# A change to a kernel

A Trainium2 kernel in raw Bass. Each change is traced through the code before it is run; then its result is given, and at the end why.

## The inputs

From the reference program:

~~~python
kernel_name = 'mk_xattn_seq_d4_seqx_r8_1d9a0a'
~~~

The reference program's inputs, by name, type and shape:

~~~text
x: float32 [16, 128, 256]
ctx_2048: float32 [16, 128, 256]
mask_1x1xSxS2_fc1: float32 [1, 1, 128, 128]
mask_Bx1xSxS2_ff1: float32 [16, 1, 128, 128]
L0_xattn_ln1_s: float32 [256]
L0_xattn_ln1_b: float32 [256]
L0_xattn_w_qkv: float32 [256, 768]
L0_xattn_b_qkv: float32 [768]
L0_xattn_w_ao: float32 [256, 256]
L0_xattn_b_ao: float32 [256]
L0_xattn_ln2_s: float32 [256]
L0_xattn_ln2_b: float32 [256]
L0_xattn_w_q: float32 [256, 256]
L0_xattn_b_q: float32 [256]
L0_xattn_w_kv: float32 [256, 512]
L0_xattn_b_kv: float32 [512]
L0_xattn_w_co: float32 [256, 256]
L0_xattn_b_co: float32 [256]
L0_xattn_ln3_s: float32 [256]
L0_xattn_ln3_b: float32 [256]
L0_xattn_w1: float32 [256, 1024]
L0_xattn_b1: float32 [1024]
L0_xattn_w2: float32 [1024, 256]
L0_xattn_b2: float32 [256]
L1_xattn_Wqkv0: float32 [3072, 128]
L1_xattn_Wqkv1: float32 [3072, 128]
L1_xattn_Winj0: float32 [3072, 128]
L1_xattn_Winj1: float32 [3072, 128]
L1_xattn_Wo: float32 [128, 1024]
L1_xattn_bo: float32 [128]
L1_xattn_r_w_bias: float32 [16, 64]
L2_xattn_Wq: float32 [16, 128]
L2_xattn_bq: float32 [16]
L2_xattn_Wk: float32 [16, 128]
L2_xattn_bk: float32 [16]
L2_xattn_Wv: float32 [128, 128]
L2_xattn_bv: float32 [128]
L3_xattn_theta_w: float32 [64, 128]
L3_xattn_theta_b: float32 [64]
L3_xattn_phi_w: float32 [64, 128]
L3_xattn_phi_b: float32 [64]
L3_xattn_g_w: float32 [64, 128]
L3_xattn_g_b: float32 [64]
L3_xattn_w_w: float32 [128, 64]
L3_xattn_w_b: float32 [128]
L3_xattn_bn_gamma: float32 [128]
L3_xattn_bn_beta: float32 [128]
L3_xattn_bn_mean: float32 [128]
L3_xattn_bn_var: float32 [128]
~~~

## The kernel

This version passes the check below. Parts that the changes do not touch are left out, as marked.

~~~python
from contextlib import ExitStack
import numpy as np
import concourse.bass as bass
from concourse import mybir
F32 = mybir.dt.float32
F32R = mybir.dt.float32r
ALU = mybir.AluOpType
ACT = mybir.ActivationFunctionType
AX = mybir.AxisListType
P = 128
B = 16
D = 256
G = 4
# ... lines 14 to 18 left out
H1, HD1 = 16, 64
NQ = H1 * HD1
# ... lines 21 to 23 left out
        self.sem = ctx.enter_context(nc.semaphore(name))
        self.per, self.unit, self.credit = per * unit, unit, credit
    def at(self, i, k=0):
        return self.sem, (i + 1) * self.per + (k + 1) * self.unit
class Banks:
    def __init__(self, ctx, nc, tag, names, banks):
        n = len(banks)
        assert len(names) % n == 0
        self.place = {name: (k % n, k // n) for k, name in enumerate(names)}
# ... lines 33 to 57 left out
ROWS = {n: k * D for k, n in enumerate(("bv0", "bao", "bcv", "bco", "b2", "bvpg"))}
def program(nc, x, ctx_in, ctxT, smask, cmask, cols_in, rows_in, wqkv_in, wao_in, wq_in, wkv_in, wco_in,
            w1_in, w2_in, wz_in, wi_in, wo_in, wqk2_in, wvpg_in, theta_in, ww_in, out, dbg=None, phases="ABC"):
    with ExitStack() as ctx:
        def sb(name, shape, c=ctx):
            return c.enter_context(nc.sbuf_tensor(name, shape, F32))
        psum = ctx.enter_context(nc.psum_tensor("psum", [P, 8, BANK], F32))
# ... lines 65 to 93 left out
def layer0(nc, v):
# ... lines 95 to 97 left out
    NB = 2
# ... lines 99 to 103 left out
    L_E, L_T, L_P, L_V, LEAD_K = 1, 3, 4, 5, 2
    VSTEP = P + HD0
    with ExitStack() as ctx:
        def sb(name, shape):
            return ctx.enter_context(nc.sbuf_tensor(name, shape, F32))
        def sem(name):
            return ctx.enter_context(nc.semaphore(name))
        events = []
        def event(name, per, unit=1, credit=1):
            e = Event(ctx, nc, name, per, unit, credit)
            events.append(e)
            return e
# ... lines 116 to 155 left out
        score_bank = [psum[:, j, :] for j in range(2)]
# ... lines 157 to 176 left out
        (keys_masked, scores_done, scores_mul, scores_add, max_done, exp_done, z_inv_done, probs_done, turned,
         probsT_done, pv_done) = (event(n, STEPS, credit=2) for n in (
             "keys_masked", "scores_done", "scores_mul", "scores_add", "max_done", "exp_done", "z_inv_done",
             "probs_done", "turned", "probsT_done", "pv_done"))
# ... lines 181 to 201 left out
        def pair(j, g, off):
            return j + off if 0 <= g + off < R0 else None
        def unit(j, g, s):
# ... lines 205 to 207 left out
            i = pair(j, g, -2 if a else 0)
# ... lines 209 to 212 left out
        def beside(j, g, s):
            return [(name, pair(j, g, off)) for name, off in BESIDE.get(s, []) if pair(j, g, off) is not None]
        def at(event, j, g, s):
            w = unit(j, g, s)
            return event.at(w[3], w[4]) if w else None
# ... lines 218 to 224 left out
        def _(sp):
# ... lines 226 to 253 left out
            for w, src, s in ((wkv, "wkv_in", w_kv), (wao, "wao_in", w_ao), (wq, "wq_in", w_q),
                              (wco, "wco_in", w_co), (w1, "w1_in", w_1), (w2, "w2_in", w_2)):
                sp.dma_start(w[:, :, :], v[src].rearrange("(c p) n -> p c n", p=P)).then_inc(s, 16)
# ... lines 257 to 259 left out
            for w, src, c in ((wz0_raw, "wz_in", 0), (wz1_raw, "wz_in", 1), (wi0_raw, "wi_in", 0)):
                sp.dma_start(w[:, :], v[src][c * P:(c + 1) * P, :]).then_inc(l1_weights_in, 16)
# ... lines 262 to 271 left out
        def _(pool):
# ... lines 273 to 293 left out
            def add_bias(i, k, dst, src, bias, used):
                pool.wait_ge(*ln_done[k].at(i))
                pool.wait_ge(*used)
                pool.tensor_tensor(dst[:, :, :], src[:, :, :], row(bias).unsqueeze(1).broadcast_to([P, NB, D]),
                                   ALU.add).then_inc(residual_biased[k].sem, 1)
            def mask_keys(a, i, u, ri, n):
                b, quad = divmod(u, QUAD)
                half, q = divmod(quad, 2)
# ... lines 302 to 304 left out
                pool.tensor_tensor(
                    km[:, n % RK, :].rearrange("p (h k) -> p h k", h=QUAD),
                    kT[a][:, half, b * P:(b + 1) * P].unsqueeze(1).broadcast_to([P, QUAD, P]),
                    head_rows[:, QUAD * q:QUAD * q + QUAD].unsqueeze(2).broadcast_to([P, QUAD, P]),
                    ALU.mult).then_inc(keys_masked.sem, 1)
            def norm(ri, n):
                pool.wait_ge(*z_inv_done.at(ri, n))
                p = ring_e[:, n % RE, :].rearrange("p (h k) -> p h k", h=QUAD)
                pool.tensor_tensor(p, p, z_inv[:, n % RE, :].unsqueeze(2).broadcast_to([P, QUAD, P]), ALU.mult)\
                    .then_inc(probs_done.sem, 1)
            def body(j, g):
                i0, i1, i2, i3 = (pair(j, g, -k) for k in range(4))
                for s in range(STEPS):
                    if unit(j, g, s + LEAD_K):
                        mask_keys(*unit(j, g, s + LEAD_K))
                    if unit(j, g, s - L_E):
                        norm(*unit(j, g, s - L_E)[3:])
# ... lines 322 to 337 left out
        def _(pe):
# ... lines 339 to 344 left out
            def norm_turn(i, k):
                name = f"T{k}"
                pe.wait_ge(*ln_done[k].at(i))
                ps = bank(name, i)
                for c in range(2):
                    for b in range(NB):
                        last = nc.tensor.transpose(ps[:, c * TOK + b * P:c * TOK + (b + 1) * P],
                                                   ln[k][:, b, c * P:(c + 1) * P], ident[:, :])
                full(name, last)
            def features_out(i, name, w, at, src):
                ps = bank(name, i)
                for m in range(2):
                    for c in range(2):
                        last = nc.tensor.matmul(ps[:, m * TOK:(m + 1) * TOK], w[:, c, at + m * P:at + (m + 1) * P],
                                                src[:, c, :], start=c == 0, stop=c == 1)
                full(name, last)
            def tokens_out(i, name, w, at, src, chunks, batches):
                ps = bank(name, i)
                for n, b in enumerate(batches):
                    for c in range(chunks):
                        last = nc.tensor.matmul(ps[:, n * D:(n + 1) * D], src[:, c, b * P:(b + 1) * P],
# ... lines 366 to 399 left out
            def scores(a, i, u, ri, n):
# ... lines 401 to 405 left out
                nc.tensor.matmul(score_bank[n % 2], qT[a][:, quad // 2, b * P:(b + 1) * P],
                                 km[:, n % RK, :], start=True, stop=True).then_inc(scores_done.sem, 1)
            def turn(ri, n):
                pe.wait_ge(*probs_done.at(ri, n))
# ... lines 410 to 414 left out
            def times_v(a, i, u, ri, n):
                b, quad = divmod(u, QUAD)
                half, q = divmod(quad, 2)
# ... lines 418 to 422 left out
                for h in range(QUAD):
                    j = QUAD * q + h
                    last = nc.tensor.matmul(pv_bank[:, 0:P], vm[a][:, b, half, j * P:(j + 1) * P],
# ... lines 426 to 451 left out
        def _(act):
            def affine(i, name, dst, bias, scale):
                banks = banks_of(name)
                act.wait_ge(*banks.full(name, i))
                for m in range(2):
                    last = nc.scalar.activation(dst[:, m, :], banks.psum(name)[:, m * TOK:(m + 1) * TOK],
                                                ACT.Identity, bias=bias[:, m:m + 1],
                                                scale=scale if isinstance(scale, float) else scale[:, m:m + 1])
                last.then_inc(banks.reads(name), 1)
            def hidden(i, f):
                act.wait_ge(*post.full(f"f{f}", i))
                act.wait_ge(*h_gate.at(i, f - 2))
                for dst, func, m in ((ring_h, ACT.Identity, 0), (ring_h, ACT.Identity, 1),
# ... lines 465 to 469 left out
            def gate(i, f):
                act.wait_ge(*h_arg.at(i, f))
                t = ring_g[:, f % 2, :]
                nc.scalar.activation(t, t, ACT.Tanh, scale=0.7978845608028654).then_inc(h_tanh.sem, 1)
            def work(name, i, j, g):
                scale = HD0 ** -0.5
# ... lines 476 to 479 left out
                elif name in ("q", "cq"):
                    wait_unit(act, scores_done, j, g, -1 if name == "q" else U - 1)
                    a = int(name == "cq")
                    affine(i, name, qT[a], bq_scaled[:, 2 * a:2 * a + 2], scale)
# ... lines 484 to 506 left out
            def body(j, g):
                for s in range(STEPS):
                    if unit(j, g, s - L_E):
                        exponentials(*unit(j, g, s - L_E)[3:])
# ... lines 511 to 524 left out
        def _(dve):
            def statistics(i, k, src):
                for b in range(NB):
                    last = nc.vector.bn_stats(stats[:, k, b, :], src[:, b, :])
# ... lines 529 to 534 left out
            def normalise(i, k, src, turned_before):
                dve.wait_ge(*rstd_done[k].at(i))
                dve.wait_ge(*turned_before)
                for b in range(NB):
                    last = nc.vector.tensor_scalar(ln[k][:, b, :], src[:, b, :], mean_var[:, k, b, 0:1],
                                                   rstd[:, k, b:b + 1], ALU.subtract, ALU.mult)
# ... lines 541 to 551 left out
            def add_product(i, name, dst, src, k):
# ... lines 553 to 556 left out
                nc.vector.tensor_tensor(dst[:, :, :].rearrange("p b d -> p (b d)"), banks.psum(name),
                                        src[:, :, :].rearrange("p b d -> p (b d)"), ALU.add)\
# ... lines 559 to 561 left out
            def polynomial(i, f):
                t, h = ring_g[:, f % 2, :], ring_h[:, f % 2, :]
                dve.wait_ge(*post.out(f"f{f}", i))
                nc.vector.tensor_scalar(t, t, 0.044715, 1.0, ALU.mult, ALU.add).then_inc(h_poly.sem, 1)
                dve.wait_ge(*h_poly.at(i, f))
                nc.vector.tensor_tensor(t, t, h, ALU.mult).then_inc(h_arg.sem, 1)
            def gated(i, f):
# ... lines 569 to 571 left out
                nc.vector.scalar_tensor_tensor(
                    out=hid[:, 2 * f:2 * f + 2, :].rearrange("p m t -> p (m t)"), in0=ring_g[:, f % 2, :],
                    scalar=1.0, in1=ring_h[:, f % 2, :], op0=ALU.add, op1=ALU.mult).then_inc(h_gate.sem, 1)
            def output(i, b):
# ... lines 576 to 579 left out
                nc.vector.scalar_tensor_tensor(out=xs[:, bass.ds(i * NB + b, 1), :].rearrange("p a d -> p (a d)"),
                                               in0=post.psum(name)[:, 0:D], scalar=0.5, in1=x_mlp[:, b, :],
                                               op0=ALU.mult, op1=ALU.add).then_inc(post.reads(name), 1)
# ... lines 583 to 595 left out
            def softmax_step(j, g, s):
                now, before = unit(j, g, s), unit(j, g, s - L_E)
                if now:
                    a, _, u, ri, n = now
                    e = ring_e[:, n % RE, :].rearrange("p (h k) -> p h k", h=QUAD)
                    mul, add = ((m[:, u // QUAD, :] if a else m[:, :]).unsqueeze(1).broadcast_to([P, QUAD, P])
# ... lines 602 to 606 left out
                    nc.vector.tensor_tensor(e, score_bank[n % 2].rearrange("p (h k) -> p h k", h=QUAD), mul,
                                            ALU.mult).then_inc(scores_mul.sem, 1)
# ... lines 609 to 618 left out
            def body(j, g):
                i0, i1, i2 = (pair(j, g, -k) for k in range(3))
                for s in range(STEPS):
# ... lines 622 to 636 left out
                    if s == 2 and g == 0:
                        dve.wait_ge(w_mask, 16)
                        nc.vector.tensor_scalar(self_add[:, :], self_mul[:, :], -1.0, 10000.0, ALU.add, ALU.mult)\
                            .then_inc(dve_consts, 1)
                        dve.wait_ge(w_consts, 32)
                        nc.vector.tensor_scalar(bq_scaled[:, 0:2], col("bq0", 0, 2), HD0 ** -0.5, None, ALU.mult)\
                            .then_inc(dve_consts, 1)
                        nc.vector.tensor_scalar(bq_scaled[:, 2:4], col("bcq", 0, 2), HD0 ** -0.5, None, ALU.mult)\
# ... lines 645 to 648 left out
                    if s == 10 and i1 is not None:
                        dve.wait_ge(*cross_mask_in.at(i1))
                        nc.vector.tensor_scalar(cross_add[:, :, :], cross_mul[:, :, :], -1.0, 10000.0,
                                                ALU.add, ALU.mult).then_inc(cross_add_made.sem, 1)
# ... lines 653 to 655 left out
def layer1(nc, v):
    (sb_, psum, xs, ident, mean_w, half_neg, col) = (v[n] for n in (
        "sb", "psum", "xs", "ident", "mean_w", "half_neg", "col"))
    (l1_weights_in, wz0_raw, wz1_raw, wi0_raw, wzl0, wzl1, wil0) = (v[n] for n in (
        "l1_weights_in", "wz0_raw", "wz1_raw", "wi0_raw", "wzl0", "wzl1", "wil0"))
    NB = 2
    R1 = B // NB
    UNITS = H1 * NB
    RE, RT = 4, 2
    L_E, L_T, L_P, L_V, L_O, L_W = 1, 2, 3, 4, 5, 1
    SCALE = HD1 ** -0.5
    with ExitStack() as ctx:
        def sb(name, shape, dt=F32):
            return ctx.enter_context(nc.sbuf_tensor(name, shape, dt))
        def sem(name):
            return ctx.enter_context(nc.semaphore(name))
        events = []
        def event(name, per, unit=1):
            e = Event(ctx, nc, "l1_" + name, per, unit)
            events.append(e)
            return e
        def place(name, shape):
            with nc.sbuf_tensor(name + "_raw", shape, F32) as raw:
                pass
            return raw, sb(name, shape, F32R)
        wi1_raw, wil1 = place("wil1", [P, 3 * NQ])
        wo_raw, wol = place("wol", [P, H1, P])
        wz = [[sb(f"wzh{c}", [P, 3 * NQ], F32R) for c in range(2)], [wzl0, wzl1]]
# ... lines 684 to 691 stand in the diff
        ub, y, ysq = (plain[:, RE * BANK + j * NB * D:RE * BANK + (j + 1) * NB * D].rearrange(
            "p (b d) -> p b d", b=NB) for j in range(3))
        pT = [sb(f"pT{p}", [P, RT, BANK], F32R) for p in ("h", "l")]
        aT = [sb(f"aT{p}", [P, RT, D], F32R) for p in ("h", "l")]
        neg_max = sb("l1_neg_max", [P, RE, 2])
        z_sum = sb("l1_z_sum", [P, RE, 2])
        z_inv = sb("l1_z_inv", [P, RE, 2])
        var_eps = sb("l1_var_eps", [P, 4])
        rstd = sb("l1_rstd", [P, 4])
        diag = ysq.rearrange("p b (h c) -> p (b h) c", h=2)
        score_bank = [psum[:, j, :] for j in range(2)]
        turn_bank = [psum[:, 2 + j, :] for j in range(2)]
        pv_bank = psum[:, 4, :]
        wo_bank = [psum[:, 7, b * D:(b + 1) * D] for b in range(NB)]
        HALF = 3 * NQ // 2
        parts = [tuple(w[:, h * HALF:(h + 1) * HALF] for w in (hi, lo, raw)) for h in range(2)
                 for hi, lo, raw in ((wz[0][0], wz[1][0], wz0_raw), (wz[0][1], wz[1][1], wz1_raw),
                                     (wi[0][0], wi[1][0], wi0_raw), (wi[0][1], wi[1][1], wi1_raw))]
        wo_parts = [tuple(w[:, g * 8:(g + 1) * 8, :].rearrange("p h o -> p (h o)") for w in (*wo, wo_raw))
                    for g in range(2)]
        wi_in, wo_in = sem("l1_wi_in"), sem("l1_wo_in")
        hi_made, lo_made, wo_hi_made, wo_lo_made = (sem(n) for n in (
            "weights_hi_made", "weights_lo_made", "wo_hi_made", "wo_lo_made"))
        names = ["q0", "k0", "v0b0", "v0b1", "q1", "k1", "q2", "k2", "v1b0", "v1b1", "q3", "k3", "mean", "var",
                 "q4", "k4", "v2b0", "v2b1", "q5", "k5", "inv0", "inv1", "q6", "k6", "v3b0", "v3b1",
                 "q7", "k7"]
        made = [n for n in names if n[0] in "qkv" and n != "var"]
        work = Banks(ctx, nc, "l1_work", names, [psum[:, 5 + j, :] for j in range(2)])
        events += work.full_ev + work.out_ev
        work_hi = event("work_hi", len(made))
        u_in = event("u_in", 1, 16)
        zu_hi = event("zu_hi", 2)
        zu_lo = event("zu_lo", 2)
        scores_done = event("scores_done", UNITS)
        max_done = event("max_done", UNITS)
        exp_done = event("exp_done", UNITS)
# ... lines 728 to 733 stand in the diff
        aT_hi = event("aT_hi", UNITS)
        aT_lo = event("aT_lo", UNITS)
        wo_done = event("wo_done", UNITS)
        y_done = event("y_done", 1)
        centred = event("centred", 1)
        squared = event("squared", 1)
        rstd_done = event("rstd_done", 1)
        diagonal = event("diagonal", 1)
        zeroed = sem("l1_zeroed")
        def unit(n):
            n %= UNITS
            return n // 4, n % 4 // 2, n % 2
        def work_at(t):
            s, r = divmod(t, 4)
            nxt = (s + 1) % 8
            if r < 2:
                return "qk"[r] + str(nxt), int(s == 7)
            return (f"v{nxt // 2}b{r - 2}", int(s == 7)) if s % 2 == 1 else (None, 0)
        T_Y, T_MEAN, T_VAR, T_INV, T_ZU = L_O, 10, 11, 18, 26
        def work_to_round(i, t, last):
            n = t - L_W
# ... lines 755 to 767 stand in the diff
            ps = work.psum(name)
            return ps if name[0] != "v" else ps.rearrange("p (c f) -> p c f", f=HD1)
        def rounds(eng, body, tail):
            body(0, first=True, last=False)
            with eng.Fori(1, R1 - 1) as i:
                body(i, first=False, last=False)
            body(R1 - 1, first=False, last=True)
            tail(R1)
        block = ctx.enter_context(nc.Block())
        @block.sync
        def _(sp):
            for e in events:
                sp.nop().then_inc(e.sem, e.per)
            def load_u(i):
                sp.dma_start(ub[:, :, :], v["ctx_in"].rearrange("b p d -> p b d")[:, bass.ds(i * NB, NB), :])\
                    .then_inc(u_in.sem, 16)
            load_u(0)
            for h in range(2):
                sp.dma_start(wi1_raw[:, h * HALF:(h + 1) * HALF],
                             v["wi_in"][P:2 * P, h * HALF:(h + 1) * HALF]).then_inc(wi_in, 16)
                sp.wait_ge(wi_in, 16 * (h + 1))
            for half in range(2):
                sp.dma_start(wo_raw[half * HD1:(half + 1) * HD1, :, :], v["wo_in"].rearrange(
                    "(h r) o -> r h o", r=HD1)).then_inc(wo_in, 16)
            with sp.Fori(1, R1) as i:
                sp.wait_ge(*zu_lo.at(i - 1, 1))
                load_u(i)
        @block.gpsimd
        def _(pool):
            def norm(i, n):
                pool.wait_ge(*z_inv_done.at(i, n))
# ... lines 799 to 804 stand in the diff
            def body(i, first, last):
# ... lines 806 to 819 stand in the diff
            rounds(pool, body, tail)
        @block.tensor
        def _(pe):
            mm = nc.tensor.matmul
            def project(i, name):
                ps = work.psum(name)
                pe.wait_ge(*work.free(name, i))
                pe.wait_ge(*zu_lo.at(i, 1))
                for c in range(2):
                    o = ps[:, c * D:(c + 1) * D]
                    for s, w in enumerate((wz, wi)):
                        for wp, xp in ((0, 0), (0, 1), (1, 0)):
                            flags = {"start": (s, wp, xp) == (0, 0, 0), "stop": (s, wp, xp) == (1, 1, 0)}
                            if name[0] in "qk":
                                at = "qk".index(name[0]) * NQ + int(name[1]) * P
                                last = mm(o, w[wp][c][:, at:at + P],
                                          zu[xp][:, s, c, :, :].rearrange("p b l -> p (b l)"), **flags)
                            else:
                                at = 2 * NQ + int(name[1]) * D
                                last = mm(o, zu[xp][:, s, c, int(name[3]), :], w[wp][c][:, at:at + D], **flags)
                last.then_inc(work.fills(name), 1)
            def scores(i, n):
                pair, h, b = unit(n)
# ... lines 843 to 853 stand in the diff
                pe.wait_ge(*pT_lo.at(i, n - 2))
                for qt in range(2):
                    for kt in range(2):
                        last = nc.tensor.transpose(turn_bank[n % 2][:, kt * D + qt * P:kt * D + (qt + 1) * P],
                                                   prob[:, n % RE, qt * D + kt * P:qt * D + (kt + 1) * P],
                                                   ident[:, :])
                last.then_inc(turned.sem, 1)
            def times_v(i, n):
                pair, h, b = unit(n)
                if n % 8 == 0:
                    pe.wait_ge(*work.out(f"v{pair // 2}b0", i))
                    pe.wait_ge(*work.out(f"v{pair // 2}b1", i))
                pe.wait_ge(*pT_lo.at(i, n))
                pe.wait_ge(*aT_lo.at(i, n - 1))
                for kt in range(2):
                    w = vs[:, pair // 2 % 2, b, kt, 2 * (pair % 2) + h, :, :].rearrange("p s f -> p (s f)")
                    for pp in range(2):
                        last = mm(pv_bank[:, 0:D], w, pT[pp][:, n % RT, kt * D:(kt + 1) * D],
                                  start=(kt, pp) == (0, 0), stop=(kt, pp) == (1, 1))
                last.then_inc(pv_done.sem, 1)
            def times_wo(i, n):
                pair, h, b = unit(n)
                head = 2 * pair + h
                pe.wait_ge(*aT_lo.at(i, n))
                if head == 0:
                    pe.wait_ge(*y_done.at(i))
                for wp, ap in ((0, 0), (0, 1), (1, 0)):
                    last = mm(wo_bank[b], wo[wp][:, head, :], aT[ap][:, n % RT, :],
                              start=(head, b, wp, ap) == (0, 0, 0, 0),
                              stop=head == H1 - 1 and (wp, ap) == (1, 0), skip_group_check=True)
                last.then_inc(wo_done.sem, 1)
            def mean(i, name):
                pe.wait_ge(*work.free(name, i))
                pe.wait_ge(*y_done.at(i))
                mm(work.psum(name), mean_w[:, :], y[:, :, :].rearrange("p b d -> p (b d)"),
                   start=True, stop=True).then_inc(work.fills(name), 1)
            def variance(i, name):
                pe.wait_ge(*work.free(name, i))
                pe.wait_ge(*squared.at(i))
                for j in range(4):
                    last = mm(work.psum(name)[:, j:j + 1], ysq[:, j // 2, j % 2 * P:(j % 2 + 1) * P],
                              mean_w[:, 0:1], start=True, stop=True)
                last.then_inc(work.fills(name), 1)
            def spread(i, name, b):
                pe.wait_ge(*work.free(name, i))
                pe.wait_ge(*diagonal.at(i))
                for j in range(2):
                    last = mm(work.psum(name)[:, j * P:(j + 1) * P], mean_w[:, :],
# ... lines 902 to 906 left out
                    if t >= L_V or not first:
                        times_v(i, t - L_V)
                    if first and t == L_O:
                        pe.wait_ge(wo_lo_made, len(wo_parts))
                    if t >= L_O or not first:
                        times_wo(i, t - L_O)
                    name, ahead = work_at(t)
                    if name and not (last and ahead):
                        project(i + ahead, name)
                    if t == T_MEAN:
                        mean(i, "mean")
                    if t in (T_INV, T_INV + 1):
                        spread(i, f"inv{t - T_INV}", t - T_INV)
                    if t >= L_T or not first:
                        turn(i, t - L_T)
                    if t == T_VAR:
                        variance(i, "var")
            def tail(i):
                for t in range(L_O):
                    if t < L_V:
                        times_v(i, t - L_V)
                    times_wo(i, t - L_O)
                    if t < L_T:
                        turn(i, t - L_T)
                mean(i, "q0")
# ... lines 932 to 938 stand in the diff
            rounds(pe, body, tail)
        @block.scalar
        def _(act):
            def exponentials(i, n):
                act.wait_ge(*max_done.at(i, n))
                act.wait_ge(*turned.at(i, n - RE))
                for qt in range(2):
                    last = nc.scalar.activation(prob[:, n % RE, qt * D:(qt + 1) * D],
                                                score_bank[n % 2][:, qt * D:(qt + 1) * D], ACT.Exp,
                                                bias=neg_max[:, n % RE, qt:qt + 1],
                                                accum_out=z_sum[:, n % RE, qt:qt + 1])
                last.then_inc(exp_done.sem, 1)
            def round_probs(i, n):
                act.wait_ge(*turned.at(i, n))
                act.wait_ge(*pv_done.at(i, n - RT))
                nc.scalar.copy(pT[0][:, n % RT, :], turn_bank[n % 2]).then_inc(pT_hi.sem, 1)
            def round_heads(i, n):
                act.wait_ge(*pv_done.at(i, n))
                act.wait_ge(*wo_done.at(i, n - RT))
                nc.scalar.copy(aT[0][:, n % RT, :], pv_bank[:, 0:D]).then_inc(aT_hi.sem, 1)
            def round_work(i, name):
                act.wait_ge(*work.full(name, i))
                tile, ps = tile_of(name), work_psum(name)
                if name[0] == "q":
                    for h in range(2):
                        at = slice(h * HD1, (h + 1) * HD1)
# ... lines 965 to 971 stand in the diff
            def round_z(i):
                if not isinstance(i, int) or i > 0:
                    act.wait_ge(*work.full("k7", i - 1))
                nc.scalar.copy(zu[0][:, 0, :, :, :], xs[:, bass.ds(i * NB, NB), :].rearrange(
                    "p b (c l) -> p c b l", c=2)).then_inc(zu_hi.sem, 1)
            def round_u(i):
                act.wait_ge(*u_in.at(i))
                nc.scalar.copy(zu[0][:, 1, :, :, :], ub[:, :, :].rearrange("p b (c l) -> p c b l", c=2))\
                    .then_inc(zu_hi.sem, 1)
            def body(i, first, last):
                for t in range(UNITS):
                    if t >= L_E or not first:
                        exponentials(i, t - L_E)
                    if t >= L_P or not first:
                        round_probs(i, t - L_P)
                    name, r = work_to_round(i, t, last)
                    if name and (t >= L_W or not first):
                        round_work(r, name)
                    if t >= L_V or not first:
                        round_heads(i, t - L_V)
                    if t == T_ZU and not last:
                        round_z(i + 1)
                    if t == T_ZU + 1 and not last:
                        round_u(i + 1)
            def tail(i):
                for t in range(L_V):
                    if t < L_E:
                        exponentials(i, t - L_E)
                    if t < L_P:
                        round_probs(i, t - L_P)
                    round_heads(i, t - L_V)
            round_z(0)
            act.wait_ge(l1_weights_in, 48)
            for n, (hi, lo, raw) in enumerate(parts):
                if n % 4 == 3:
                    act.wait_ge(wi_in, 16 * (n // 4 + 1))
# ... lines 1008 to 1014 stand in the diff
                    act.wait_ge(wo_in, 32)
                    for hi, lo, raw in wo_parts:
                        nc.scalar.copy(hi, raw).then_inc(wo_hi_made, 1)
            rounds(act, body, tail)
        @block.vector
        def _(dve):
            def maxima(i, n):
                dve.wait_ge(*scores_done.at(i, n))
                dve.wait_ge(*exp_done.at(i, n - RE))
                nc.vector.tensor_reduce(neg_max[:, n % RE, :], score_bank[n % 2].rearrange("p (t c) -> p t c", t=2),
                                        AX.X, ALU.max, negate=True).then_inc(max_done.sem, 1)
            def inverse_sums(i, n):
                dve.wait_ge(*exp_done.at(i, n))
                dve.wait_ge(*probs_done.at(i, n - RE))
                nc.vector.reciprocal(z_inv[:, n % RE, :], z_sum[:, n % RE, :]).then_inc(z_inv_done.sem, 1)
            def rest_probs(i, n):
                dve.wait_ge(*pT_hi.at(i, n))
                nc.vector.tensor_tensor(pT[1][:, n % RT, :], turn_bank[n % 2], pT[0][:, n % RT, :].bitcast(F32),
                                        ALU.subtract).then_inc(pT_lo.sem, 1)
            def rest_heads(i, n):
                dve.wait_ge(*aT_hi.at(i, n))
                nc.vector.tensor_tensor(aT[1][:, n % RT, :], pv_bank[:, 0:D], aT[0][:, n % RT, :].bitcast(F32),
                                        ALU.subtract).then_inc(aT_lo.sem, 1)
            def rest_work(i, name):
                dve.wait_ge(*work_hi.at(i, made.index(name)))
                tile, ps = tile_of(name), work_psum(name)
                if name[0] == "q":
                    for h in range(2):
                        at = slice(h * HD1, (h + 1) * HD1)
                        hi, lo = tile[h]
                        last = nc.vector.scalar_tensor_tensor(
# ... lines 1046 to 1053 stand in the diff
            def rest_z(i):
                dve.wait_ge(*zu_hi.at(i, 0))
                z = xs[:, bass.ds(i * NB, NB), :].rearrange("p b (c l) -> p c b l", c=2)
                nc.vector.tensor_tensor(zu[1][:, 0, :, :, :], z, zu[0][:, 0, :, :, :].bitcast(F32), ALU.subtract)\
                    .then_inc(zu_lo.sem, 1)
            def rest_u(i):
                dve.wait_ge(*zu_hi.at(i, 1))
                nc.vector.tensor_tensor(zu[1][:, 1, :, :, :], ub[:, :, :].rearrange("p b (c l) -> p c b l", c=2),
                                        zu[0][:, 1, :, :, :].bitcast(F32), ALU.subtract).then_inc(zu_lo.sem, 1)
            def residual(i):
                dve.wait_ge(*wo_done.at(i, -1))
                for b in range(NB):
                    last = nc.vector.scalar_tensor_tensor(
                        out=y[:, b, :], in0=wo_bank[b], scalar=col("bo"),
                        in1=xs[:, bass.ds((i - 1) * NB + b, 1), :].rearrange("p a d -> p (a d)"),
                        op0=ALU.add, op1=ALU.add)
                last.then_inc(y_done.sem, 1)
            def centre(i, name):
                dve.wait_ge(*work.full(name, i))
                yy = y[:, :, :].rearrange("p b d -> p (b d)")
                nc.vector.tensor_tensor(yy, yy, work.psum(name), ALU.subtract)\
                    .then_inc(work.reads(name), 1)
                dve.wait_ge(*work.out(name, i))
                nc.vector.tensor_tensor(ysq[:, :, :], y[:, :, :], y[:, :, :], ALU.mult).then_inc(squared.sem, 1)
            def read_variance(i, name):
# ... lines 1079 to 1081 left out
            def make_diagonal(i):
                dve.wait_ge(*rstd_done.at(i))
                for j in range(4):
                    last = nc.vector.tensor_scalar(diag[:, j, :], ident[:, :], rstd[:, j:j + 1], float(P),
                                                   ALU.mult, ALU.mult)
                last.then_inc(diagonal.sem, 1)
            def output(i, name, b, first=False):
                dve.wait_ge(*work.full(name, i))
                ps = work.psum(name)[:, 0:D]
                to = y[:, b, :] if first else xs[:, bass.ds((i - 1) * NB + b, 1), :].rearrange("p a d -> p (a d)")
                nc.vector.tensor_tensor(to, y[:, b, :], ps, ALU.mult).then_inc(work.reads(name), 1)
            def body(i, first, last):
                for t in range(UNITS):
# ... lines 1095 to 1100 left out
                    if t >= L_E or not first:
                        inverse_sums(i, t - L_E)
                    if t >= L_P or not first:
                        rest_probs(i, t - L_P)
                    name, r = work_to_round(i, t, last)
                    if name and (t >= L_W or not first):
# ... lines 1107 to 1112 left out
                        read_variance(i, "var")
                    if t == T_VAR + 2:
                        make_diagonal(i)
                    if t in (T_INV, T_INV + 1):
                        output(i, f"inv{t - T_INV}", t - T_INV, first)
                    if t == T_ZU and not last:
                        rest_z(i + 1)
                    if t == T_ZU + 1 and not last:
                        rest_u(i + 1)
            def tail(i):
                for t in range(L_V):
                    if t < L_E:
                        inverse_sums(i, t - L_E)
                    if t < L_P:
                        rest_probs(i, t - L_P)
                    rest_heads(i, t - L_V)
                residual(i)
                centre(i, "q0")
                read_variance(i, "k0")
                make_diagonal(i)
                output(i, "v0b0", 0)
                output(i, "v0b1", 1)
            rest_z(0)
            for n, (hi, lo, raw) in enumerate(parts):
                dve.wait_ge(hi_made, n + 1)
# ... lines 1138 to 1144 stand in the diff
def layers23(nc, v):
    (psum, xs, ident, half_neg, col) = (v[n] for n in ("psum", "xs", "ident", "half_neg", "col"))
    DK = 16
    CI = 64
    RE, RT = 4, 2
    with ExitStack() as ctx:
        def sb(name, shape, dt=F32):
            return ctx.enter_context(nc.sbuf_tensor(name, shape, dt))
        def sem(name):
            return ctx.enter_context(nc.semaphore(name))
        events = []
        def event(name, per, unit=1):
            e = Event(ctx, nc, "l2_" + name, per, unit)
            events.append(e)
            return e
        wqk = sb("wqk2", [P, 2 * DK])
        wvpg = sb("wvpg", [P, D])
        wtheta = sb("wtheta", [P, CI])
        ww = sb("ww", [CI, P])
        bvpg = sb("bvpg", [P, D])
        bn = sb("bn", [P, 4])
        cg = sb("cg", [P, G, D])
        xg = sb("l2_xg", [P, G, D])
        q2 = sb("q2", [P, G, D])
        k2 = sb("k2", [P, G, D])
# ... lines 1170 to 1180 left out
        score_bank = [psum[:, j, :] for j in range(2)]
# ... lines 1182 to 1192 left out
        probs_done = event("probs_done", G)
# ... lines 1194 to 1200 left out
        zeroed = sem("l2_zeroed")
# ... lines 1202 to 1230 left out
        def _(pool):
            pool.memset(q2[:, :, :], 0.0).then_inc(zeroed, 1)
            pool.memset(k2[:, :, :], 0.0).then_inc(zeroed, 1)
            pool.memset(gT[:, :, :], 0.0).then_inc(zeroed, 1)
            pool.tensor_scalar(bn[:, 0:1], col("bn_var"), EPS, None, ALU.add).then_inc(bn_step, 1)
            pool.tensor_tensor(bn[:, 3:4], col("w_b"), col("bn_mean"), ALU.subtract).then_inc(bn_step, 1)
# ... lines 1237 to 1239 left out
            pool.tensor_tensor(bn[:, 2:3], bn[:, 1:2], col("gamma"), ALU.mult).then_inc(bn_step, 1)
            pool.wait_ge(bn_step, 4)
            pool.tensor_tensor(bn[:, 3:4], bn[:, 3:4], bn[:, 2:3], ALU.mult).then_inc(bn_step, 1)
# ... lines 1243 to 1245 left out
        def _(pe):
            mm = nc.tensor.matmul
# ... lines 1248 to 1251 left out
            pe.wait_ge(zeroed, 3)
            with pe.Fori(0, ROUNDS) as i:
                pe.wait_ge(*x_copied.at(i))
                for m in range(2):
                    mm(bank(f"q{m}", i)[0:DK, :], wqk[:, 0:DK], two(xg, m), start=True, stop=True)\
                        .then_inc(work.fills(f"q{m}"), 1)
                pe.wait_ge(*ctx_in.at(i))
                for m in range(2):
                    mm(bank(f"k{m}", i)[0:DK, :], wqk[:, DK:2 * DK], two(cg, m), start=True, stop=True)\
                        .then_inc(work.fills(f"k{m}"), 1)
                for b in range(G):
                    ps = bank(f"w{b}", i)
                    for j in range(2):
                        last = mm(ps[:, j * D:(j + 1) * D], cg[:, b, j * P:(j + 1) * P], wvpg[:, :],
# ... lines 1266 to 1269 left out
                def scores(b):
                    pe.wait_ge(*exp_done.at(i, b - 2))
                    for qt in range(2):
                        last = mm(score_bank[b % 2][:, qt * D:(qt + 1) * D], q2[:, b, qt * P:(qt + 1) * P],
                                  k2[:, b, :], start=True, stop=True)
                    last.then_inc(scores_done.sem, 1)
                def turn(b):
                    pe.wait_ge(*probs_done.at(i, b))
                    pe.wait_ge(*probsT_done.at(i, b - 2))
                    for qt in range(2):
                        for kt in range(2):
                            last = nc.tensor.transpose(turn_bank[b % 2][:, kt * D + qt * P:kt * D + (qt + 1) * P],
                                                       prob[:, b % RE, qt * D + kt * P:qt * D + (kt + 1) * P],
                                                       ident[:, :])
                    last.then_inc(turned.sem, 1)
                def times_v(b):
                    pe.wait_ge(*probsT_done.at(i, b))
                    pe.wait_ge(*x2_done.at(i, b - 2))
                    for kt in range(2):
                        last = mm(pv_bank[b % 2], vpg[:, b, kt, 0:P], pT[:, b % RT, kt * D:(kt + 1) * D],
# ... lines 1290 to 1295 left out
                ps = bank("g", i)
                for b in range(G):
                    for j in range(2):
                        last = mm(ps[0:CI, b * CI:(b + 1) * CI], vpg[:, b, j, P + CI:D], vpg[:, b, j, P:P + CI],
# ... lines 1300 to 1306 left out
                ps = bank("h", i)
                for b in range(G):
                    last = mm(ps[:, b * P:(b + 1) * P], gT[:, b, :], ww[:, :], start=True, stop=True)
# ... lines 1310 to 1315 left out
                mm(bank("t0", i)[0:CI, :], wtheta[:, :], two(x2, 0), start=True, stop=True)\
# ... lines 1317 to 1319 left out
                mm(bank("t1", i)[0:CI, :], wtheta[:, :], two(x2, 1), start=True, stop=True)\
                    .then_inc(work.fills("t1"), 1)
                pe.wait_ge(*work.out("h", i))
                for m in range(2):
                    pe.wait_ge(*work.out(f"t{m}", i))
                    ps = bank(f"y{m}", i)
                    for b in (2 * m, 2 * m + 1):
                        last = mm(ps[:, b % 2 * D:(b % 2 + 1) * D], hw[:, b, :], theta[:, b, :],
# ... lines 1328 to 1330 left out
        def _(act):
            act.wait_ge(zeroed, 3)
            with act.Fori(0, ROUNDS) as i:
                act.wait_ge(*x2_done.at(i - 1, G - 1))
                nc.scalar.copy(xg[:, :, :], xs[:, bass.ds(i * G, G), :]).then_inc(x_copied.sem, 1)
                for name, t, bias in (("q", q2, "bq2"), ("k", k2, "bk2")):
                    for m in range(2):
                        act.wait_ge(*work.full(f"{name}{m}", i))
                        nc.scalar.activation(two(t, m)[0:DK, :], work.psum(f"{name}{m}")[0:DK, :],
                                             ACT.Identity, bias=col(bias, p=DK)).then_inc(work.reads(f"{name}{m}"), 1)
                def exponentials(b):
                    act.wait_ge(*max_done.at(i, b))
                    act.wait_ge(*turned.at(i, b - RE))
                    for qt in range(2):
                        last = nc.scalar.activation(prob[:, b % RE, qt * D:(qt + 1) * D],
                                                    score_bank[b % 2][:, qt * D:(qt + 1) * D], ACT.Exp,
                                                    bias=neg_max[:, b % RE, qt:qt + 1],
                                                    accum_out=z_sum[:, b % RE, qt:qt + 1])
# ... lines 1349 to 1357 left out
                nc.scalar.activation(gT[:, :, 0:CI], work.psum("g")[0:CI, 0:G * CI].rearrange(
                    "p (b c) -> p b c", b=G), ACT.Identity, scale=1.0 / D).then_inc(work.reads("g"), 1)
# ... lines 1360 to 1367 left out
                for m in range(2):
                    act.wait_ge(*work.full(f"t{m}", i))
                    nc.scalar.activation(two(theta, m), work.psum(f"t{m}")[0:CI, :], ACT.Identity,
                                         bias=col("theta_b", p=CI)).then_inc(work.reads(f"t{m}"), 1)
        @block.vector
        def _(dve):
            dve.wait_ge(weights_in, 80)
            dve.wait_ge(bn_step, 6)
            with dve.Fori(0, ROUNDS) as i:
                def maxima(b):
                    dve.wait_ge(*scores_done.at(i, b))
                    dve.wait_ge(*exp_done.at(i, b - RE))
                    nc.vector.tensor_reduce(neg_max[:, b % RE, :], score_bank[b % 2].rearrange(
                        "p (t c) -> p t c", t=2), AX.X, ALU.max, negate=True).then_inc(max_done.sem, 1)
                def values(b):
                    dve.wait_ge(*work.full(f"w{b}", i))
                    nc.vector.tensor_tensor(vpg[:, b, :, :], work.psum(f"w{b}").rearrange(
                        "p (j n) -> p j n", j=2), bvpg[:, :].unsqueeze(1).broadcast_to([P, 2, D]), ALU.add)\
                        .then_inc(work.reads(f"w{b}"), 1)
                def norm(b):
# ... lines 1388 to 1391 left out
                    nc.vector.tensor_tensor(e, e, z_inv[:, b % RE, :].unsqueeze(2).broadcast_to([P, 2, D]),
                                            ALU.mult).then_inc(probs_done.sem, 1)
# ... lines 1394 to 1409 left out
                for m in range(2):
# ... lines 1411 to 1413 left out
                    nc.vector.tensor_scalar(two(fin, m), work.psum(f"y{m}"), bn[:, 2:3], bn[:, 3:4],
                                            ALU.mult, ALU.add).then_inc(work.reads(f"y{m}"), 1)
# ... lines 1416 to 1427 left out
    for name, (at, n) in COLS.items():
# ... lines 1429 to 1459 left out
~~~

## The check

Each version is built for the chip and then run in the instruction-level simulator with its race detector on. The run must end, and the outputs must be finite and agree with the reference within bounds. A version can fail by a data race, a semaphore race, a deadlock, NaN or inf, wrong values, a read of memory that it has not written, or a refusal by the build. The simulator fills memory that was never written with NaN and refuses most reads of bytes that still belong to an earlier tile.

## Change 1, to the kernel above

~~~diff
--- before.py
+++ after.py
@@ -684,8 +684,7 @@
         wi = [[sb(f"wih{c}", [P, 3 * NQ], F32R) for c in range(2)], [wil0, wil1]]
         wo = [sb("woh", [P, H1, P], F32R), wol]
         zu = [sb(f"zu{p}", [P, 2, 2, NB, P], F32R) for p in ("h", "l")]
-        q = [sb(f"q{p}", [P, 2, 2, 2, NB, P], F32R) for p in ("h", "l")]
-        k = [sb(f"k{p}", [P, 2, 2, NB, P], F32R) for p in ("h", "l")]
+        q, k_hi, k_lo = (sb(n, [P, 2, 2, 2, NB, P], F32R) for n in ("q", "k_hi", "k_lo"))
         vs = sb("vs", [P, 2, NB, 2, 4, 2, HD1], F32R)
         plain = sb("plain", [P, RE * BANK + 3 * NB * D])
         prob = plain[:, 0:RE * BANK].rearrange("p (s n) -> p s n", s=RE)
@@ -728,6 +727,7 @@
         z_inv_done = event("z_inv_done", UNITS)
         probs_done = event("probs_done", UNITS)
         turned = event("turned", UNITS)
+        keys_doubled = event("keys_doubled", H1)
         pT_hi = event("pT_hi", UNITS)
         pT_lo = event("pT_lo", UNITS)
         pv_done = event("pv_done", UNITS)
@@ -755,13 +755,14 @@
             name, ahead = work_at(n % UNITS)
             ahead += -1 if n < 0 else 0
             return (name, i + ahead) if name and not (last and ahead == 1) else (None, 0)
+        def head_tile(t, slot, h, half):
+            return t[half * HD1:(half + 1) * HD1, slot, h, :, :, :].rearrange("p c b l -> p (c b l)")
         def tile_of(name):
             slot = int(name[1]) % 2
-            if name[0] == "q":
-                return [[(w[h * HD1:(h + 1) * HD1, slot, h, :, :, :].rearrange("p c b l -> p (c b l)"))
-                         for w in q] for h in range(2)]
-            if name[0] == "k":
-                return [w[:, slot, :, :, :].rearrange("p c b l -> p (c b l)") for w in k]
+            if name[0] in "qk":
+                hi, lo = (q, q) if name[0] == "q" else (k_hi, k_lo)
+                return [(head_tile(hi, slot, h, h), head_tile(lo, slot, h, 1 - h if name[0] == "q" else h))
+                        for h in range(2)]
             d = vs[:, slot, int(name[3]), :, :, :, :].rearrange("p c h s f -> p (c h) s f")
             return [d[:, :, s, :] for s in range(2)]
         def work_psum(name):
@@ -799,6 +800,11 @@
                 e = prob[:, n % RE, :].rearrange("p (t c) -> p t c", t=2)
                 pool.tensor_tensor(e, e, z_inv[:, n % RE, :].unsqueeze(2).broadcast_to([P, 2, D]), ALU.mult)\
                     .then_inc(probs_done.sem, 1)
+            def double_keys(i, pair, h):
+                pool.wait_ge(*work_hi.at(i, made.index(f"k{pair}")))
+                src = head_tile(k_hi, pair % 2, h, h).bitcast(F32)
+                pool.tensor_tensor(head_tile(k_hi, pair % 2, h, 1 - h), src, src, ALU.max)\
+                    .then_inc(keys_doubled.sem, 1)
             def inverse_std(i, name):
                 pool.wait_ge(*work.out(name, i))
                 pool.tensor_tensor(rstd[:, :], var_eps[:, :], half_neg[:, 0:4], ALU.pow).then_inc(rstd_done.sem, 1)
@@ -806,14 +812,19 @@
                 for t in range(UNITS):
                     if t >= L_E or not first:
                         norm(i, t - L_E)
+                    for h in range(2):
+                        name, r = work_to_round(i, t - h, last)
+                        if t >= L_W + h and name and name[0] == "k":
+                            double_keys(r, int(name[1]), h)
                     if t == T_VAR + 1:
                         inverse_std(i, "var")
             def tail(i):
                 for t in range(L_E):
                     norm(i, t - L_E)
                 inverse_std(i, "k0")
-            pool.memset(q[0][:, :, :, :, :, :].bitcast(F32), 0.0).then_inc(zeroed, 1)
-            pool.memset(q[1][:, :, :, :, :, :].bitcast(F32), 0.0).then_inc(zeroed, 1)
+            pool.memset(k_lo[:, :, :, :, :, :].bitcast(F32), 0.0).then_inc(zeroed, 1)
+            for h in range(2):
+                double_keys(0, 0, h)
             for g, (hi, lo, raw) in enumerate(wo_parts):
                 pool.wait_ge(wo_hi_made, g + 1)
                 pool.tensor_tensor(lo, raw, hi.bitcast(F32), ALU.subtract).then_inc(wo_lo_made, 1)
@@ -843,11 +854,13 @@
                 if n % 4 == 0:
                     pe.wait_ge(*work.out(f"q{pair}", i))
                     pe.wait_ge(*work.out(f"k{pair}", i))
+                if n % 2 == 0:
+                    pe.wait_ge(*keys_doubled.at(i, 2 * pair + h))
                 pe.wait_ge(*exp_done.at(i, n - 2))
                 for qt in range(2):
-                    for qp, kp in ((0, 0), (0, 1), (1, 0)):
-                        last = mm(score_bank[n % 2][:, qt * D:(qt + 1) * D], q[qp][:, pair % 2, h, qt, b, :],
-                                  k[kp][:, pair % 2, :, b, :], start=(qp, kp) == (0, 0), stop=(qp, kp) == (1, 0))
+                    for kp, k in enumerate((k_hi, k_lo)):
+                        last = mm(score_bank[n % 2][:, qt * D:(qt + 1) * D], q[:, pair % 2, h, qt, b, :],
+                                  k[:, pair % 2, h, :, b, :], start=kp == 0, stop=kp == 1)
                 last.then_inc(scores_done.sem, 1)
             def turn(i, n):
                 pe.wait_ge(*probs_done.at(i, n))
@@ -932,7 +945,7 @@
                 variance(i, "k0")
                 spread(i, "v0b0", 0)
                 spread(i, "v0b1", 1)
-            pe.wait_ge(zeroed, 2)
+            pe.wait_ge(zeroed, 1)
             for name in names[:4]:
                 pe.wait_ge(lo_made, len(parts) // 2 if name in ("q0", "k0") else len(parts))
                 project(0, name)
@@ -965,7 +978,9 @@
                         last = nc.scalar.activation(tile[h][0], ps[at, :], ACT.Identity,
                                                     bias=col("rwb", int(name[1]))[at, :])
                 elif name[0] == "k":
-                    last = nc.scalar.activation(tile[0], ps, ACT.Identity, scale=SCALE)
+                    for h in range(2):
+                        last = nc.scalar.activation(tile[h][0], ps[h * HD1:(h + 1) * HD1, :], ACT.Identity,
+                                                    scale=SCALE)
                 else:
                     last = nc.scalar.copy(tile[0], ps)
                 last.then_inc(work_hi.sem, 1)
@@ -1008,7 +1023,7 @@
                 nc.scalar.copy(hi, raw).then_inc(hi_made, 1)
                 if n == 3:
                     round_u(0)
-            act.wait_ge(zeroed, 2)
+            act.wait_ge(zeroed, 1)
             for name in names[:4]:
                 round_work(0, name)
                 if name == "k0":
@@ -1046,8 +1061,11 @@
                             out=lo, in0=ps[at, :], scalar=col("rwb", int(name[1]))[at, :], in1=hi.bitcast(F32),
                             op0=ALU.add, op1=ALU.subtract)
                 elif name[0] == "k":
-                    last = nc.vector.scalar_tensor_tensor(out=tile[1], in0=ps, scalar=SCALE,
-                                                          in1=tile[0].bitcast(F32), op0=ALU.mult, op1=ALU.subtract)
+                    for h in range(2):
+                        hi, lo = tile[h]
+                        last = nc.vector.scalar_tensor_tensor(
+                            out=lo, in0=ps[h * HD1:(h + 1) * HD1, :], scalar=SCALE, in1=hi.bitcast(F32),
+                            op0=ALU.mult, op1=ALU.subtract)
                 else:
                     last = nc.vector.tensor_tensor(tile[1], ps, tile[0].bitcast(F32), ALU.subtract)
                 last.then_inc(work.reads(name), 1)
@@ -1138,7 +1156,7 @@
                 nc.vector.tensor_tensor(lo, raw, hi.bitcast(F32), ALU.subtract).then_inc(lo_made, 1)
                 if n == 3:
                     rest_u(0)
-            dve.wait_ge(zeroed, 2)
+            dve.wait_ge(zeroed, 1)
             for name in names[:4]:
                 rest_work(0, name)
             rounds(dve, body, tail)
~~~

### Trace

**Step 1. The hunks.**
- Tiles: `q` pair and `k` pair become `q`, `k_hi`, `k_lo`, each `[P, 2, 2, 2, NB, P]` F32R.
- New event `keys_doubled`, per H1 = 16.
- `head_tile` is added. `tile_of` for q gives hi in half h and lo in half 1-h of one tile; for k both are in half h.
- Pool gains `double_keys`, called in the body and twice in the prologue. Two q memsets become one of `k_lo`.
- `scores` waits on `keys_doubled` and issues two matmuls per `qt` instead of three.
- The three `zeroed` waits go from 2 to 1.
- ACT and DVE write k in two 64-partition halves.

**Step 2. Space.** The old tiles were 2 × 2048 + 2 × 1024 floats per partition, which is 24576 bytes. The new ones are 3 × 2048 floats, also 24576 bytes. Growth is zero. One semaphore is added.

**Step 3. Is the product still the same sum?** For head h, q holds q_hi in half h and q_lo in half 1-h. `k_hi` holds the rounded key in both halves. `k_lo` holds the rest in half h and zero in half 1-h. The matmul over 128 partitions with `k_hi` gives q_hi·k_hi + q_lo·k_hi; with `k_lo` it gives q_hi·k_lo + q_lo·0. Those are the same three terms as before. `start=kp == 0, stop=kp == 1` opens and closes each group. The second group, qt = 1, starts only after qt = 0 has finished, so clearing the bits of the shared bank costs nothing.

**Step 4. Shapes.** `head_tile` is `[64, 2, NB, 128]` flattened to 64 × 512. `project` fills `ps` as c, then (b l), the same order. `k[:, pair % 2, h, :, b, :]` is `[128, 2, 128]`, or 256 keys, against an output of 256 columns. `q[:, pair % 2, h, qt, b, :]` is 128 × 128. The loop variable `k` in `scores` is local and hides nothing that the printed lines use.

**Step 5. Is every byte read also written?** q lost its memset. For h = 0, ACT writes partitions 0–63 and DVE 64–127; for h = 1 the halves swap. Both heads of the slot are fully covered, and `scores` waits on `work.out(q{pair})`, which DVE raises after the lo writes. `k_hi` has half h from ACT and half 1-h from Pool. `k_lo` has half h from DVE, and half 1-h from the memset of the whole tile. That zero half is never overwritten: k's lo is `head_tile(lo, slot, h, h)`. No hole remains.

**Step 6. The `zeroed` count.** One memset gives one increment, and PE, ACT and DVE each wait for 1. DVE's first `k_lo` write comes after that wait, so write-after-write against the memset is ordered. No wait for 2 is left in the printed layer1 lines.

**Step 7. Order and count of `keys_doubled`.** The prologue calls `double_keys(0, 0, h)` for h = 0, 1. In the body, `work_to_round(i, t - h, last)` has n = t - h - 1, and a k name needs n % 4 == 1. Trip t = 2, h = 0 gives n = 1, k1; t = 3, h = 1 gives k1 again. A middle trip, t = 14 and 15, gives n = 13, s = 3, k4. The last, t = 30 and 31, gives n = 29, k0 with ahead 1.

At t = 0 and 1 negative n maps to v names, so no spurious call occurs. Round i therefore produces k0 (made earlier), then k1 to k7: 16 increments in the order 2·pair + h.

SP credits 16. `at(0, 0)` is 17, met by the first prologue increment; `at(0, 15)` is 32; `at(1, 0)` is 33, met by k0 of round 1 at t = 30. In the last round k0 is suppressed, as for ACT. Each value has one Pool increment that completes it on top of the credit.

**Step 8. Can Pool's doubling race ACT?** `double_keys` waits `work_hi.at(i, made.index("k…"))`. ACT puts that increment on the second of its two k activations, on a queue the Trainium skill (PSUM page) calls strict FIFO. Both halves have thus been produced. DVE reads the same half h, and its read against Pool's read of this SBUF tile is harmless.

**Step 9. Can the other half be overwritten under a reader?** Pair p reuses the slot of p - 2. `work_at` projects k{p} at t = 4(p-1)+1, while the scores of p - 2 run through t = 4(p-1)-1. PE issues those first, and the Trainium skill (TensorE page) states that matmuls complete in program order. ACT, Pool and DVE all follow `work.full(k{p})` directly or through `work_hi`, so every old matmul read is over.

Conversely, ACT could overwrite `k_hi` while Pool still copies pair p - 2. Scores of p - 2 wait for both of its `keys_doubled` values, and `project` of k{p} lies after those scores. DVE's new q lo write in half 1-h is ordered by the same chain.

**Step 10. Does PE see both writers?** At n % 4 == 0 it waits `work.out` for q and k; at n % 2 == 0 it waits `keys_doubled` for (pair, h). n = 0 covers h = 0 and n = 2 covers h = 1; b = 1 follows in order.

**Step 11. Deadlock.** Prologue: Pool blocks on ACT's k0 before `wo_lo_made`. ACT's k0 needs PE's project, which needs `zeroed`, already signalled, and weights split by ACT and DVE. The `wo` copies belong to the `name == "k0"` branch. `round_work(0, name)` precedes it, so Pool is released.

Steady trip: PE `scores(4)` needs Pool t = 2, that is `norm(1)` and ACT's k1 at t = 2, from `project` at PE t = 1. `scores(6)` needs Pool t = 3, after `norm(2)`, which depends on `scores(2)`. For the wrap, `scores(i+1, 2)` needs Pool t = 31 after `norm(30)`, which depends on `scores(i, 30)`. All dependencies point backwards, and no cycle forms.

**Step 12. Operand rules.** DVE's q lo instruction reads PSUM, `hi` and `col` all from half h and writes the other half. Only one tensor input is PSUM and only one is SBUF, so the two-SBUF-input hang on the Trainium skill's VectorE page does not arise. Starts are 0 and 64.

Pool's `ALU.max` of src with itself touches SBUF only, and both inputs share a quadrant. Its output starts 64 partitions away. The GPSIMD page says each core works on its native 16 partitions, and the Trainium skill does not state a ban on an output with another start partition. This stays a residual doubt. The output is F32R from already rounded values, so it is exact. No Pool instruction reads what another Pool instruction wrote here.

**Step 13. Weighing.** Counts, slots, zero halves and wait chains all agree. The riskiest access is Pool's write of `k_hi` half 1-h; it is closed towards PE by `pe.wait_ge(*keys_doubled.at(i, 2 * pair + h))` and towards old readers by `work_hi`. A refusal over the partition shift is possible but unsupported. The forecast is that the version passes.

Verdict before the run: it passes the check (chance of passing: 86 in 100).

### Result

The version was refused by the build.

~~~text
AssertionError: tensor_tensor on nc.gpsimd: max with in0 dt.float32, in1 dt.float32 and out dt.float32r has no Pool-engine datapath: with a floating-point out the Pool engine runs only pow, or add, subtract and mult on floating-point inputs (neuron-cc: NCC_IBIR766 "the Pool engine only supports pow/add/subtract/mult for float TensorTensor", or NCC_IXCG966 / NCC_IXCG083 when in0 is a 32- or 64-bit integer); use nc.vector.tensor_tensor
  line 83, in program: layer1(nc, locals())
  line 796, in layer1: @block.gpsimd
  line 827, in _: double_keys(0, 0, h)
  line 806, in double_keys: pool.tensor_tensor(head_tile(k_hi, pair % 2, h, 1 - h), src, src, ALU.max)\
~~~

## Trying a fix

The message refuses one Pool instruction: a `tensor_tensor` with `max`, in0 and in1 float32 and out float32r. With a floating-point output, Pool has only pow, or add, subtract and mult on floating-point inputs. The traceback ends at lines 827 and 806 of the failing version: the prologue's `double_keys(0, 0, h)` and its `ALU.max`. `src` is `k_hi` viewed by `.bitcast(F32)`, while the output keeps the tile's F32R. The change brought that line in, using max of a value with itself as a copy. The body calls the same function, so one definition covers every doubling. A repair has to supply an exact move of the rounded keys into half 1 - h, with the wait and increment kept. `pool.tensor_copy` does this on the same engine; moving it to VectorE, as the message suggests, would disturb its queue order. Printed Pool `tensor_tensor` lines elsewhere use ADD, MULT, SUBTRACT or POW.

~~~diff
--- before.py
+++ after.py
@@ -804,5 +804,5 @@
                 pool.wait_ge(*work_hi.at(i, made.index(f"k{pair}")))
                 src = head_tile(k_hi, pair % 2, h, h).bitcast(F32)
-                pool.tensor_tensor(head_tile(k_hi, pair % 2, h, 1 - h), src, src, ALU.max)\
+                pool.tensor_copy(head_tile(k_hi, pair % 2, h, 1 - h), src)\
                     .then_inc(keys_doubled.sem, 1)
             def inverse_std(i, name):
~~~

The copy has no ALU operation to refuse, and its F32R output receives values that ScalarE already rounded, so it is exact. The wait on `work_hi`, the 16 `keys_doubled` increments per round and all tile space stay as they were. The remaining risks are a refusal of the float32 to float32r copy or of the 64-partition shift on Pool, and a race that the build error hid. The traced wait chains make the last unlikely, so a pass is expected. Chance of passing: 85 in 100.

The patched version failed with a data race.

~~~text
RaceCondition: Serialization hazard (Pool instruction with Q7 core 0 reading SBUF partitions 64-79 then Pool instruction with Q7 core 4 reading SBUF partitions 64-79): the earlier instruction is Pool instruction #344 and engine Pool is only synchronized with Pool instructions through #342 when the current instruction issues; two Q7 cores both reading, or both writing, the same 16 SBUF partitions at the same time can corrupt data and hang the Pool engine (seen on trn2 hardware). Make the Pool engine wait for the earlier instruction's completion before it issues the current one.
Earlier instruction:
I-4140 :  PL TensorCopy wait:S[l1_work_hi]>=26 out=[dt.float32r@k_hi_set+512:[[2048, 64], [1, 512]]] in=[dt.float32@k_hi_set+131584:[[2048, 64], [1, 512]]]  update:S[l1_keys_doubled]++1
Current instruction:
[cut]
~~~

### A second try, on top of the first

The run shows the first fault gone: the copy builds, and a race that the refusal hid now appears. The named copy waits for 26 on `work_hi`, 24 of credit plus 2, and reads `k_hi` from 131584 = 64 * 2048 + 512, so it is the prologue's h = 1 call. Pool's Q7 cores count from an operand's start partition: core 0 reads 64-79 there, while core 4 does in a 128-partition instruction. The current instruction is cut; the `wo_parts` `tensor_tensor` likely is it. The body has the same clash: `norm` precedes and follows each copy, and the h = 0 output also starts at 64. Repair needs a completion wait on both sides. `keys_doubled`, waited inside `double_keys`, guards every later instruction; `probs_done` of `norm(i, t - L_E)` guards the body copy. Before the prologue copies, `work_hi` already covers the memset through ScalarE's `zeroed` wait.

~~~diff
--- before.py
+++ after.py
@@ -806,4 +806,5 @@
                 pool.tensor_copy(head_tile(k_hi, pair % 2, h, 1 - h), src)\
                     .then_inc(keys_doubled.sem, 1)
+                pool.wait_ge(*keys_doubled.at(i, 2 * pair + h))
             def inverse_std(i, name):
                 pool.wait_ge(*work.out(name, i))
@@ -816,4 +817,5 @@
                         name, r = work_to_round(i, t - h, last)
                         if t >= L_W + h and name and name[0] == "k":
+                            pool.wait_ge(*probs_done.at(i, t - L_E))
                             double_keys(r, int(name[1]), h)
                     if t == T_VAR + 1:
~~~

Each doubling now begins after the preceding `norm` has finished and ends before Pool issues anything more, so differently counted cores cannot meet on the same partitions. Both waits name increments that Pool has already issued, which rules out a new cycle. Copies occur only at t >= 2, so `t - L_E` is at least 1. Counts, credits and space are unchanged. What remains is a hidden second fault or an ordering that the detector does not credit; a pass is likely. Chance of passing: 86 in 100.

The patched version passed the check.

The run confirms the copy and both waits together; no run tested either wait alone, and the patched version was not run on a chip. The patch cures both faults. It gives up Pool's overlap between a copy and its neighbouring instructions. Between the two prologue copies the wait is more than needed, since cores 0 to 3 serve both operands of each. The printed code shows no other place to mend.

## Why change 1 failed

Two rules decide the case. The first comes from the build's message: with a floating-point output, a Pool `tensor_tensor` runs only pow, or add, subtract and mult on floating-point inputs. The build stopped at the first such call, so no order was tested.

The second appeared once the program built. Pool's cores are counted from the start partition of each operand, and two cores that both read, or both write, the same 16 partitions at the same time are a hazard on trn2. It concerns partitions, not bytes, so unrelated tiles clash too. Queue order does not prevent it: the Trainium skill's GPSIMD page says that a core starts the next instruction once its own share is done.

Before the change, the printed layer1 Pool instructions started at partition 0 and each core kept its own partitions, so they needed no wait for this among themselves. The copies to and from the half at 64 ended that, and a completion wait on each side keeps the differently counted cores apart in time.

On a chip. The build refuses this version, so no program exists and nothing reaches a chip.

The trace in hindsight. Step 12 went wrong. It names "Pool's `ALU.max` of src with itself" and checks memory, partitions and rounding, but never the operation. The printed code gave a warning: every other printed Pool `tensor_tensor` uses add, mult, subtract or pow, and the other printed `ALU.max` uses are `nc.vector.tensor_reduce`. That pattern does not prove the rule, but it marks max as new on this engine.

Its doubt about the shift of 64 partitions looked for a refusal. The patched version keeps the shift, and the build accepts it; the danger was the order of the cores. The remark on native partitions is inexact, since cores are counted from the operand's start partition. "No Pool instruction reads what another Pool instruction wrote here" asks about bytes, where shared partitions were the question.

Step 13 closes Pool's write of `k_hi` only towards PE and the old readers, leaves out Pool's own neighbours, and wrongly forecasts a pass. The recount of steps 2 and 7 holds: 24576 bytes before and after, and 16 increments per round with `at(0, 0)` equal to 17.

To carry over. When a change adds a Pool `tensor_tensor`, check the ALU operation itself against what Pool runs for a floating-point output (pow, add, subtract, mult by the message). When an operand starts at another partition than those of the neighbouring Pool instructions, count the cores of each from its own start. Where two different cores then both read, or both write, the same 16 partitions, look for a completion wait between the two instructions.
